# A change to a kernel

A Trainium2 kernel in raw Bass. Each change is traced through the code before it is run; then its result is given, and at the end why.

## The inputs

From the reference program:

~~~python
kernel_name = 'mk_gnn_resnorm_d4_gnn_r16_e4ee1d'
~~~

The reference program's inputs, by name, type and shape:

~~~text
x: float32 [6250, 64]
src: int32 [200000]
dst: int32 [200000]
edge_attr_16: float32 [200000, 16]
edge_attr_8: float32 [200000, 8]
edge_weight: float32 [200000]
L0_gnn_W_rad1: float32 [8, 64]
L0_gnn_b_rad1: float32 [64]
L0_gnn_W_rad2: float32 [64, 64]
L0_gnn_b_rad2: float32 [64]
L0_gnn_W_sph1: float32 [16, 64]
L0_gnn_b_sph1: float32 [64]
L0_gnn_W_sph2: float32 [64, 64]
L0_gnn_b_sph2: float32 [64]
L0_gnn_Wq: float32 [64, 64]
L0_gnn_Wk: float32 [64, 64]
L0_gnn_Wv: float32 [64, 64]
L2_gnn_W1: float32 [32, 68]
L2_gnn_b1: float32 [32]
L2_gnn_W2: float32 [6, 32]
L2_gnn_b2: float32 [6]
L3_gnn_W1: float32 [64, 64]
L3_gnn_b1: float32 [64]
L3_gnn_W2: float32 [64, 64]
L3_gnn_b2: float32 [64]
~~~

## The kernel

This version passes the check below. Parts that the changes do not touch are left out, as marked.

~~~python
import concourse.bass as bass
from concourse import mybir
from contextlib import ExitStack, nullcontext
import numpy as np
F32, BF16, I32, I16, U8 = mybir.dt.float32, mybir.dt.bfloat16, mybir.dt.int32, mybir.dt.int16, mybir.dt.uint8
ALU, ACT, AX = mybir.AluOpType, mybir.ActivationFunctionType, mybir.AxisListType
N_NODES, D = 6250, 64
N_EDGES = 200000
NB = 50
NL = N_NODES // NB
TE = 125
NT = N_EDGES // TE
# ... lines 13 to 40 left out
def prepare(nc, io, tbl, key_rows, block_rows, sorted_rows, zeros, zeroed):
    with ExitStack() as ctx:
        sb = lambda name, shape, dt: ctx.enter_context(nc.sbuf_tensor(f"prep_{name}", shape, dt))
        sem = ctx.enter_context(Semaphores(nc))
# ... lines 45 to 55 left out
        with nc.Block() as blk:
# ... lines 57 to 78 left out
            def _(dve):
# ... lines 80 to 84 left out
                def split(which, block, read):
                    link(dve.tensor_copy(node[:], ends[:, which, :]))
                    if read:
                        dve.sem_inc(cols_read, 1)
                    link(dve.tensor_scalar(lane[:], node[:], 1.0 / NB, -0.49, ALU.mult, ALU.add))
                    link(dve.tensor_scalar(lane[:], lane[:], 12582912.0, None, ALU.add))
                    link(dve.tensor_scalar(lane[:], lane[:], 12582912.0, None, ALU.subtract))
                    link(dve.scalar_tensor_tensor(block[:], lane[:], -float(NB), node[:], ALU.mult, ALU.add))
                dve.wait_ge(cols_in, 48)
                split(0, block_d, True)
                link(dve.tensor_scalar(tbl[:, :, 0], lane[:], 1.0, None, ALU.add))
                link(dve.tensor_copy(tbl[:, :, 4], node[:]))
                split(1, block_s, True)
# ... lines 98 to 104 left out
                split(0, block_d, False)
                split(1, block_s, False)
# ... lines 107 to 109 left out
def sort_edges(nc, io, tbl, key_rows, block_rows, sorted_rows, zeros, zeroed, n_spilled):
    with ExitStack() as ctx:
        sb = lambda name, shape, dt: ctx.enter_context(nc.sbuf_tensor(f"sort_{name}", shape, dt))
        pb = lambda name, shape: ctx.enter_context(nc.psum_tensor(f"sort_{name}", shape, F32))
        sem = ctx.enter_context(Semaphores(nc))
# ... lines 115 to 117 left out
        before = sb("before", [TE, 2, TE], BF16)
# ... lines 119 to 157 left out
        step, hots, rows_read, hidden_ps = sem("step"), sem("hots"), sem("rows_read"), sem("hidden_ps")
# ... lines 159 to 161 left out
        padded, taken = sem.of_pool_dma("padded"), sem("taken")
        H = G // 2
        N_CONST = 16 * 12
        with nc.Block() as blk:
            @blk.sync
            def _(sp):
# ... lines 168 to 187 left out
                with sp.Fori(0, NG // 2 - 1) as it:
                    for u in two:
                        sp.wait_ge(rows_read, 2 * it + (u + 1))
                        sp.sem_inc(taken, 1)
                        sp.wait_ge(hidden_ps, 4 * it + (2 * u + 2))
                        sp.sem_inc(taken, 1)
                        loads(u, bass.ds((2 * it + (2 + u)) * (G * TE), G * TE))
            @blk.gpsimd
            def _(pool):
# ... lines 197 to 204 left out
                with pool.Fori(0, NG // 2) as it:
                    for u in two:
                        pool.wait_ge(rows_ready, 2 * it + (u + 1))
                        pool.sem_inc(taken, 1)
# ... lines 209 to 222 left out
            def _(act):
                act.wait_ge(const_in, N_CONST)
                def group(n, first):
                    u = 1 if first == 1 else n[1]
                    n = n[0]
                    for j in range(G):
                        if j in (1, 3):
                            h = j // 2
                            act.wait_ge(hidden_ps, 2 * n + (h + 1))
                            if h == 0 and first is None:
# ... lines 233 to 243 left out
            def _(pe):
# ... lines 245 to 248 left out
                def group(n, it, u, first):
# ... lines 250 to 256 left out
                    pe.wait_ge(hots, n + 1)
# ... lines 258 to 291 left out
            def _(dve):
# ... lines 293 to 296 left out
                def group_hots(g, it, u, first):
# ... lines 298 to 310 left out
                    dve.tensor_scalar(hot_dt[u][:], block_row[u][:], lane_col[0:NB, 0:1], None,
                                      ALU.is_equal).then_inc(hots, 1)
# ... lines 313 to 316 left out
                def places(g, it, u, done):
                    at = STEPS * g + 2 if done else STEPS * g + 1
# ... lines 319 to 346 left out
                    nxt(dve.tensor_tensor(spill_row[:], spill_ps[:, 0, :], spill_ps[:, 1, :], ALU.subtract))
                    nxt(dve.tensor_tensor(spill_row[:], spill_row[:], upto[:], ALU.add))
                    nxt(dve.scalar_tensor_tensor(spill_row[:], spill_row[:], float(N_SLOTS), slot_row[:],
                                                 ALU.add, ALU.subtract))
# ... lines 351 to 368 left out
                link(dve.tensor_scalar(pad_f[:], pad_f[:], 12582911.0, None, ALU.subtract), at + 4)
                dve.tensor_copy(n_spilled[:], pad_f[:])
def project(nc, tag, x, weights, out, ident, n_out):
    with ExitStack() as ctx:
        sb = lambda name, shape, dt: ctx.enter_context(nc.sbuf_tensor(f"{tag}_{name}", shape, dt))
        pb = lambda name, shape: ctx.enter_context(nc.psum_tensor(f"{tag}_{name}", shape, F32))
        sem = ctx.enter_context(Semaphores(nc))
# ... lines 376 to 380 left out
        taken = sem("taken")
        staged, turned, turned_sb, product, kept = (sem(n) for n in ("staged", "turned", "turned_sb", "product", "kept"))
        with nc.Block() as blk:
# ... lines 384 to 397 left out
            def _(pe):
                pe.sem_inc(kept, 2)
                with pe.Fori(0, NB // 2) as it:
                    for u in two:
                        pe.wait_ge(staged, 2 * it + (u + 1))
                        pe.sem_inc(taken, 1)
# ... lines 404 to 427 left out
                sp.dma_start(iota_f[:], io["iota"]).then_inc(loaded, 16)
                sp.wait_ge(loaded, 96)
            @blk.vector
            def _(dve):
                dve.wait_ge(loaded, 96)
                dve.tensor_scalar(iota1[:], iota_f[:], 1.0, None, ALU.add)
                dve.tensor_copy(ident16[:], ident[:])
def split_qkv(nc, qkv, q_parts, kv_parts, qkv_rows):
    with ExitStack() as ctx:
        sem = ctx.enter_context(Semaphores(nc))
        step, out = sem("step"), sem("qkv_out")
        with nc.Block() as blk:
            @blk.sync
            def _(sp):
                sp.dma_start(qkv_rows.rearrange("(p b) d -> p (b d)", b=NB), qkv[:].rearrange("p b d -> p (b d)"))\
                  .then_inc(out, 16)
                sp.wait_ge(out, 16)
            @blk.vector
            def _(dve):
                n = [0]
                def link(ins):
                    n[0] += 1
                    ins.then_inc(step, 1)
                    dve.wait_ge(step, n[0])
                def split(parts, whole):
                    for i in range(2):
                        link(dve.tensor_copy(parts[:, :, i, :], whole))
                        link(dve.tensor_tensor(whole, whole, parts[:, :, i, :], ALU.subtract))
                    dve.tensor_copy(parts[:, :, 2, :], whole)
                dve.wait_ge(out, 16)
                split(q_parts, qkv[:, :, 0:D])
                split(kv_parts, qkv[:, :, D:3 * D])
N_RP = NB // 2
QUADS = NB // 2
Q_LOAD = 5
S_LOAD = 2 * Q_LOAD
GROUP = D + 1
MW = 3 * GROUP + 1
N_QUADS = N_RP * QUADS
N_LOADS = N_QUADS // Q_LOAD
def build_graph(nc, sorted_rows, q_parts, kv_parts, iota1, ident16, node_sums, w_all, hot_rows, src_rows, counts,
                counts_t):
    QW, SUM, KEPT = 2, 4, 5
    RING = 5
    with ExitStack() as ctx:
        sb = lambda name, shape, dt: ctx.enter_context(nc.sbuf_tensor(f"graph_{name}", shape, dt))
        pb = lambda name, shape, dt=F32: ctx.enter_context(nc.psum_tensor(f"graph_{name}", shape, dt))
        sem = ctx.enter_context(Semaphores(nc))
        two = range(2)
        edges = [sb(f"edges{b}", [128, 2, S_LOAD, ROW], F32) for b in two]
        w_one = [sb(f"w_one{b}", [128, 2, S_LOAD, 2], F32) for b in two]
        hot_d = [sb(f"hot_d{b}", [128, 2, S_LOAD, 128], BF16) for b in two]
        hot_s = [sb(f"hot_s{b}", [128, 2, S_LOAD, 128], BF16) for b in two]
        hot_t = [sb(f"hot_t{b}", [128, 2, 2, S_LOAD, 128], HOT) for b in two]
        st_c = [sb(f"st_c{b}", [128, 2, S_LOAD, 128], U8) for b in two]
        st_t = [sb(f"st_t{b}", [128, S_LOAD, 2, 128], U8) for b in two]
        qw = sb("qw", [128, 4, D], F32)
        qwk = sb("qwk", [128, 4, D], F32)
        alpha = sb("alpha", [128, 32], F32)
        parts = [sb(f"parts{i}", [128, 4, MW], F32) for i in range(RING)]
        none = sb("none", [128, 2 * 128], BF16)
        ps_t = [pb(f"ps_t{u}", [128, 2, 2, 2, 128], BF16) for u in two]
        ps_c = [pb(f"ps_c{v}", [128, 2, 2, 128]) for v in two]
        ps_kv = [pb(f"ps_kv{u}", [128, 4, 128]) for u in two]
        ps_q = pb("ps_q", [128, 8, D])
        ps_o = pb("ps_o", [128, 4, 128])
        loaded = [sem(f"loaded{b}") for b in two]
        stored_d = [sem(f"stored_d{b}") for b in two]
        stored_s = [sem(f"stored_s{b}") for b in two]
# ... lines 497 to 504 stand in the diff
            body(None, QUADS, 0)
            with eng.Fori(0, N_RP // 2) as it:
                body(it, 2 * QUADS, QUADS)
        class Quad:
            def __init__(self, it, g):
                self.it, self.g = it, g
                self.n = g if it is None else 2 * QUADS * it + g
                self.j = g % Q_LOAD
                self.load = g // Q_LOAD
                self.b = self.load % 2
                self.sp = g % QUADS
                self.s = slice(2 * self.j, 2 * self.j + 2)
            def back(self, lag):
                return Quad(self.it, self.g - lag) if self.it is not None or self.g >= lag else None
            def pair(self):
                return self.g // QUADS if self.it is None else 2 * self.it + self.g // QUADS
            def rows(self):
                r = self.pair()
                return slice(2 * r, 2 * r + 2) if isinstance(r, int) else bass.ds(2 * r, 2)
            def loads_before(self, lag=0):
                m = self.load // 2 + 1 - lag
                return m if self.it is None else QUADS // Q_LOAD * self.it + m
            def src(self):
                h = self.load % (QUADS // Q_LOAD)
                return slice(h * S_LOAD, (h + 1) * S_LOAD)
        with nc.Block() as blk:
            @blk.sync
            def _(sp):
                def store(x):
                    b = x.b
                    sp.wait_ge(hots, x.n + Q_LOAD)
                    sp.sem_inc(taken, 1)
                    sp.dma_start(hot_rows[x.rows(), :, x.src(), :].rearrange("h p s d -> p h (s d)"),
                                 hot_d[b][:].rearrange("p h s d -> p h (s d)")).then_inc(stored_d[b], 16)
                    sp.wait_ge(turned_sb, x.n + Q_LOAD)
                    sp.sem_inc(taken, 1)
                    sp.dma_start(src_rows[x.rows(), :, x.src(), :].rearrange("h p s d -> p h (s d)"),
                                 hot_t[b][:, 1].rearrange("p h s d -> p h (s d)")).then_inc(stored_s[b], 16)
                    sp.wait_ge(counts_sb, 2 * x.n + 2 * Q_LOAD)
                    sp.sem_inc(taken, 1)
                    sp.dma_start(counts[x.rows(), :, x.src(), :].rearrange("h p s d -> p h (s d)"),
                                 st_c[b][:].rearrange("p h s d -> p h (s d)")).then_inc(stored_c[b], 16)
                    sp.dma_start(counts_t[x.src(), :, x.rows(), :].rearrange("s p h d -> p s (h d)"),
                                 st_t[b][:].rearrange("p s h d -> p s (h d)")).then_inc(stored_c[b], 16)
                def load(x):
                    if x.it is not None or x.load >= 2:
                        sp.wait_ge(qws, x.n - Q_LOAD)
                        sp.sem_inc(taken, 1)
                        sp.wait_ge(weights_kept, (x.load - 1) if x.it is None else
                                   2 * QUADS // Q_LOAD * x.it + (x.load - 1))
                        sp.sem_inc(taken, 1)
                    sp.dma_start(edges[x.b][:].rearrange("r h s c -> r h (s c)"),
                                 by_slot[x.rows(), :, x.src(), :].rearrange("h r s c -> r h (s c)"))\
                      .then_inc(loaded[x.b], 16)
                def body(it, count, base):
                    for i in range(0, count, Q_LOAD):
                        x = Quad(it, base + i)
                        if (old := x.back(2 * Q_LOAD)) is not None:
                            store(old)
                        load(x)
                over(sp, body)
                for lag in (2, 1):
                    store(Quad(None, N_QUADS - lag * Q_LOAD))
                for b, n in ((0, (N_LOADS + 1) // 2), (1, N_LOADS // 2)):
                    sp.wait_ge(stored_d[b], 16 * n)
                    sp.wait_ge(stored_s[b], 16 * n)
                    sp.wait_ge(stored_c[b], 32 * n)
            @blk.gpsimd
            def _(pool):
                def keep_weights(x):
                    pool.wait_ge(loaded[x.b], 16 * x.loads_before())
# ... lines 576 to 585 stand in the diff
                    if x.j == 0:
                        pool.wait_ge(weights_kept, x.load + 1 if x.it is None else
# ... lines 588 to 618 stand in the diff
                    act.wait_ge(turned, x.n + 1)
                    if x.j == 0 and (x.it is not None or x.load >= 2):
                        act.wait_ge(looked, x.n - Q_LOAD)
                        act.wait_ge(stored_s[x.b], 16 * x.loads_before(1))
                    act.activation(hot_t[x.b][:, :, :, x.s, :].rearrange("p e t v d -> p e t (v d)"),
                                   ps_t[x.g % 2][:].rearrange("p e t v d -> p e t (v d)"),
                                   ACT.Copy).then_inc(turned_sb, 1)
                def keep_counts(x, v):
                    act.wait_ge(counted, 2 * x.n + (v + 1))
                    if x.j == 0 and v == 0 and (x.it is not None or x.load >= 2):
                        act.wait_ge(stored_c[x.b], 32 * x.loads_before(1))
                    act.activation(st_c[x.b][:, :, 2 * x.j + v, :], ps_c[v][:, 0], ACT.Copy)
                    act.activation(st_t[x.b][:, 2 * x.j + v, :, :], ps_c[v][:, 1], ACT.Copy).then_inc(counts_sb, 1)
                def body(it, count, base):
                    for i in range(count):
                        x = Quad(it, base + i)
                        turn(x)
                        for v in two:
                            keep_counts(x, v)
                over(act, body)
            @blk.tensor
            def _(pe):
                def transposes(x):
                    pe.wait_ge(hots, x.n + 1)
                    if x.it is not None or x.g >= 2:
                        pe.wait_ge(turned_sb, x.n - 1)
                    for t in two:
                        for v in two:
                            for e, hot in enumerate((hot_d, hot_s)):
                                last = nc.tensor.transpose(ps_t[x.g % 2][:, e, t, v], hot[x.b][:, t, 2 * x.j + v],
                                                           ident16[:])
                    last.then_inc(turned, 1)
                def count(x):
                    for v in two:
                        if x.it is not None or x.g >= 1:
                            pe.wait_ge(counts_sb, 2 * x.n + (v - 1))
                        for t in two:
                            dst, src = (hot[x.b][:, t, 2 * x.j + v] for hot in (hot_d, hot_s))
                            nc.tensor.matmul(ps_c[v][:, 1, t], dst, src, start=True, stop=True, skip_group_check=True)
                            last = nc.tensor.matmul(ps_c[v][:, 0, t], src, dst, start=True, stop=True,
                                                    skip_group_check=True)
                        last.then_inc(counted, 1)
                def look_up(x):
                    u = x.g % 2
                    pe.wait_ge(turned_sb, x.n + 1)
                    if x.it is not None or x.g >= 1:
                        pe.wait_ge(qws, x.n)
                    if x.it is not None or x.g >= 2:
                        pe.wait_ge(msgs, x.n - 1)
                    for t in two:
                        d = x.pair()
                        q = q_parts[:, 2 * d + t] if isinstance(d, int) else \
                            q_parts[:, bass.ds(2 * d + t, 1)].rearrange("p a i d -> p (a i) d")
                        for v in two:
                            s = 2 * x.sp + v
                            d_t, s_t = (hot_t[x.b][0:NL, e, t, 2 * x.j + v] for e in two)
                            for i in range(3):
                                nc.tensor.matmul(ps_q[:, 2 * t + v], d_t, q[:, i], start=i == 0, stop=i == 2,
                                                 skip_group_check=True)
                            for i in range(3):
                                last = nc.tensor.matmul(ps_kv[u][:, 2 * t + v], s_t, kv_parts[:, s, i], start=i == 0,
                                                        stop=i == 2, skip_group_check=True)
                    last.then_inc(looked, 1)
                def add_up(x):
                    p16 = parts[x.g % RING][:].bitcast(BF16)
                    pe.wait_ge(rests, x.n + 1)
                    if x.sp == 0 and (x.it is not None or x.g >= QUADS):
                        pe.wait_ge(added, x.pair())
                    if x.sp == 0:
                        nc.tensor.matmul(ps_o[:, 0:2].rearrange("p t c -> p (t c)"), none[:, 0:128], none[:],
                                         start=True, stop=True, skip_group_check=True)
                    for t in two:
                        for v in two:
                            for i in (2, 1, 0):
                                width = GROUP + 1 if i == 2 else GROUP
                                first = 2 * i * GROUP + 1
                                last = nc.tensor.matmul(ps_o[:, t, 0:width], hot_d[x.b][:, t, 2 * x.j + v],
                                                        p16[:, 2 * t + v, first:first + 2 * width - 1:2],
                                                        start=False, stop=True,
                                                        skip_group_check=True)
                    last.then_inc(summed, 1)
                def body(it, n, base):
                    for i in range(n):
                        x = Quad(it, base + i)
                        transposes(x)
                        count(x)
                        if (old := x.back(1)) is not None:
                            look_up(old)
                        if (old := x.back(SUM)) is not None:
                            add_up(old)
                pe.wait_ge(cleared, 1)
                over(pe, body)
                look_up(Quad(None, N_QUADS - 1))
                for g in range(N_QUADS - SUM, N_QUADS):
                    add_up(Quad(None, g))
            @blk.vector
            def _(dve):
                def one_hots(x):
                    if x.j == 0:
                        dve.wait_ge(loaded[x.b], 16 * x.loads_before())
                        if x.it is not None or x.load >= 2:
                            dve.wait_ge(summed, x.n - Q_LOAD)
                            dve.wait_ge(stored_d[x.b], 16 * x.loads_before(1))
                    for e, hot in enumerate((hot_d, hot_s)):
                        lanes = edges[x.b][:, :, x.s, DST_LANE + e]
                        last = dve.tensor_tensor(hot[x.b][:, :, x.s, :],
                                                 iota1[:].unsqueeze(1).unsqueeze(1).to_broadcast([128, 2, 2, 128]),
                                                 lanes.unsqueeze(3).to_broadcast([128, 2, 2, 128]), ALU.is_equal)
                    last.then_inc(hots, 1)
                def q_times_w(x):
                    dve.wait_ge(looked, x.n + 1)
                    if x.it is not None or x.g >= 1:
                        dve.wait_ge(products, x.n)
                    dve.tensor_tensor(qw[:].rearrange("p (t v) d -> p t v d", t=2),
                                      ps_q[:, 0:4].rearrange("p (t v) d -> p t v d", t=2),
                                      edges[x.b][:, :, x.s, 0:D], ALU.mult).then_inc(qws, 1)
                def times_k(x):
                    dve.wait_ge(qws, x.n + 1)
                    if x.it is not None or x.g >= 1:
                        dve.wait_ge(alphas, x.n)
                    dve.tensor_tensor(qwk[:], ps_kv[x.g % 2][:, :, 0:D], qw[:], ALU.mult).then_inc(products, 1)
                def sum_heads(x):
                    dve.wait_ge(products, x.n + 1)
                    if x.it is not None or x.g >= 1:
                        dve.wait_ge(msgs, x.n)
                    dve.tensor_reduce(alpha[:], qwk[:].rearrange("p b (a c) -> p (b a) c", c=8), AX.X, ALU.add)\
                       .then_inc(alphas, 1)
                def message(x):
                    dve.wait_ge(alphas, x.n + 1)
                    if x.it is not None or x.g >= RING:
                        dve.wait_ge(summed, x.n - (RING - 1))
                    dve.tensor_tensor(parts[x.g % RING][:, :, 0:D].rearrange("p b (a c) -> p b a c", c=8),
# ... lines 751 to 756 stand in the diff
                def step(x, new):
                    if new:
                        one_hots(x)
                    if (last := x.back(KEPT)) is not None and last.sp == QUADS - 1:
                        add_sums(last)
# ... lines 762 to 769 stand in the diff
                        times_k(now)
                def body(it, count, base):
                    for i in range(count):
                        step(Quad(it, base + i), True)
                over(dve, body)
                for g in range(N_QUADS, N_QUADS + KEPT):
                    step(Quad(None, g), False)
YB = NB + 1
def spill_messages(nc, io, sorted_rows, qkv_rows, y_rows, y_sb, n_spilled, ident):
    YW = D + 2
    with ExitStack() as ctx:
        sb = lambda name, shape, dt: ctx.enter_context(nc.sbuf_tensor(f"spill_{name}", shape, dt))
        pb = lambda name, shape, dt=F32: ctx.enter_context(nc.psum_tensor(f"spill_{name}", shape, dt))
        sem = ctx.enter_context(Semaphores(nc))
        edges = sb("edges", [TE, ROW], F32)
        before = sb("before", [TE, TE], F32)
        lane_col = sb("lane_col", [TE, 1], F32)
        zeros = sb("zeros", [TE, YB * YW], F32)
        dst_at, src_at, to = sb("dst_at", [TE, 1], I32), sb("src_at", [TE, 1], I32), sb("to", [TE, 1], I32)
        of_dst, of_src = sb("of_dst", [TE, 3 * D], F32), sb("of_src", [TE, 3 * D], F32)
        same, earlier = sb("same", [TE, TE], F32), sb("earlier", [TE, TE], F32)
        seen, spare = sb("seen", [TE, 1], F32), sb("spare", [TE, 1], F32)
        qw, alpha = sb("qw", [TE, D], F32), sb("alpha", [TE, 8], F32)
        msg = sb("msg", [TE, YW], F32)
        total = sb("total", [TE, YW], F32)
        ps_id, ps_sum = pb("ps_id", [128, 512]), pb("ps_sum", [128, 512])
        const, cleared, loaded, ids = (sem(n) for n in ("const", "cleared", "loaded", "ids"))
        row_ids, matched, summed, ready = (sem(n) for n in ("row_ids", "matched", "summed", "ready"))
        rows, added = sem.of_pool_dma("spill_rows"), sem.of_pool_dma("spill_added")
        step, taken, y_in = sem("step"), sem("taken"), sem("y_in")
        with nc.Block() as blk:
            @blk.sync
            def _(sp):
                n = sp.value_load(n_spilled[0:1, 0:1], min_val=1, max_val=NT + 1)
                sp.dma_start(before[:], io["tri"][0:TE, 0:TE]).then_inc(const, 16)
                sp.dma_start(lane_col[:], io["lanes"][0:TE, :]).then_inc(const, 16)
                sp.wait_ge(cleared, 1)
                sp.dma_start(y_rows.rearrange("(p b) c -> p (b c)", b=YB), zeros[:]).then_inc(const, 16)
                with sp.Fori(0, n) as t:
                    sp.wait_ge(added, 16 * t)
                    sp.sem_inc(taken, 1)
                    sp.dma_start(edges[:], sorted_rows[bass.ds(N_SLOTS + t * TE, TE), :]).then_inc(loaded, 16)
                sp.wait_ge(added, 16 * n)
                sp.sem_inc(taken, 1)
                sp.dma_start(y_sb, y_rows[0:N_NODES, :].rearrange("(p b) c -> p (b c)", b=NB)).then_inc(y_in, 16)
                sp.wait_ge(y_in, 16)
            @blk.gpsimd
            def _(pool):
                n = pool.value_load(n_spilled[0:1, 0:1], min_val=1, max_val=NT + 1)
                pool.memset(zeros[:], 0.0).then_inc(cleared, 1)
                pool.wait_ge(const, 48)
                with pool.Fori(0, n) as t:
                    pool.wait_ge(ids, t + 1)
                    pool.sem_inc(taken, 1)
                    pool.indirect_dma_start(out=of_dst[:], out_offset=None, in_=qkv_rows,
                                            in_offset=bass.IndirectOffsetOnAxis(dst_at[:, 0:1], 0)).then_inc(rows, 16)
                    pool.indirect_dma_start(out=of_src[:], out_offset=None, in_=qkv_rows,
                                            in_offset=bass.IndirectOffsetOnAxis(src_at[:, 0:1], 0)).then_inc(rows, 16)
                    pool.wait_ge(ready, t + 1)
                    pool.sem_inc(taken, 1)
                    pool.indirect_dma_start(out=y_rows, out_offset=bass.IndirectOffsetOnAxis(to[:, 0:1], 0),
                                            in_=total[:], in_offset=None, compute_op=ALU.add).then_inc(added, 16)
                    pool.wait_ge(added, 16 * t + 16)
            @blk.tensor
            def _(pe):
                n = pe.value_load(n_spilled[0:1, 0:1], min_val=1, max_val=NT + 1)
                with pe.Fori(0, n) as t:
                    pe.wait_ge(loaded, 16 * t + 16)
                    nc.tensor.matmul(ps_id[0:TE, 0:TE], edges[:, DST:DST + 1].to_broadcast([TE, TE]),
                                     ident[0:TE, 0:TE], start=True, stop=True).then_inc(row_ids, 1)
                    pe.wait_ge(matched, t + 1)
                    nc.tensor.matmul(ps_sum[0:TE, 0:YW], same[:], msg[:], start=True, stop=True).then_inc(summed, 1)
            @blk.vector
            def _(dve):
                n = dve.value_load(n_spilled[0:1, 0:1], min_val=1, max_val=NT + 1)
                dve.wait_ge(const, 48)
                with dve.Fori(0, n) as t:
# ... lines 847 to 858 left out
                    link(dve.scalar_tensor_tensor(spare[:], lane_col[:], float(N_NODES), edges[:, DST:DST + 1],
                                                  ALU.add, ALU.subtract))
# ... lines 861 to 872 left out
                    dve.wait_ge(summed, t + 1)
# ... lines 874 to 896 left out
def layer_norm(nc, tag, x, add, scale, tmp, out=None, out_rows=None):
    with ExitStack() as ctx:
# ... lines 899 to 904 left out
        with nc.Block() as blk:
            @blk.vector
            def _(dve):
# ... lines 908 to 915 left out
                link(dve.tensor_tensor(x[:], x[:], wide(mean), ALU.subtract))
# ... lines 917 to 926 left out
            if out_rows is not None:
# ... lines 928 to 932 left out
def spread(nc, tag, n_passes, matrix, gather, scatter, io, sorted_rows, rows, y_rows, n_spilled,
           ident, xs, parts, sums, y_sb, post_vector, post_scalar, before_vector=None):
# ... lines 935 to 938 left out
    with ExitStack() as ctx:
        sb = lambda name, shape, dt: ctx.enter_context(nc.sbuf_tensor(f"{tag}_{name}", shape, dt))
        pb = lambda name, shape, dt=F32: ctx.enter_context(nc.psum_tensor(f"{tag}_{name}", shape, dt))
        sem = ctx.enter_context(Semaphores(nc))
# ... lines 943 to 947 left out
        before = sb("before", [TE, TE], F32)
# ... lines 949 to 959 left out
        summed, ready, added, y_in = sem("summed"), sem("ready"), sem.of_pool_dma(f"{tag}_added"), sem("y_in")
        row_done, row_kept, step, taken = sem("row_done"), sem("row_kept"), sem("step"), sem("taken")
# ... lines 962 to 966 left out
        with nc.Block() as blk:
            @blk.sync
            def _(sp):
# ... lines 970 to 973 left out
                with passes(sp) as k:
                    sp.wait_ge(xs_ready, k + 1)
                    sp.sem_inc(taken, 1)
# ... lines 977 to 979 left out
                    with sp.Fori(0, n) as t:
                        sp.wait_ge(added, (k * n + t) * 16)
                        sp.sem_inc(taken, 1)
                        sp.dma_start(edges[:], sorted_rows[bass.ds(N_SLOTS + t * TE, TE), :]).then_inc(got, 16)
                    sp.wait_ge(added, (k * n + n) * 16)
                    sp.sem_inc(taken, 1)
# ... lines 986 to 989 left out
            def _(pool):
                n = count(pool)
                pool.memset(zeros[:], 0.0).then_inc(cleared, 1)
                with passes(pool) as k:
                    pool.wait_ge(table, 32 * k + 32)
                    pool.sem_inc(taken, 1)
                    with pool.Fori(0, n) as t:
                        pool.wait_ge(ids, k * n + t + 1)
                        pool.sem_inc(taken, 1)
# ... lines 999 to 1002 left out
                        pool.sem_inc(taken, 1)
                        pool.indirect_dma_start(out=y_rows, out_offset=bass.IndirectOffsetOnAxis(to[:, 0:1], 0),
                                                in_=total[:], in_offset=None, compute_op=ALU.add).then_inc(added, 16)
                        pool.wait_ge(added, (k * n + t) * 16 + 16)
            @blk.scalar
            def _(act):
                def load(r, u):
# ... lines 1010 to 1022 left out
                for u in two:
                    load(u, u)
                with passes(act) as k:
                    with act.Fori(0, N2) as r2:
                        for u in two:
                            done_with(k, r2, u)
                            load(2 * r2 + (2 + u), u)
                    for u in two:
                        done_with(k, N2, u)
                        load(u, u)
# ... lines 1033 to 1037 left out
            def _(pe):
                n = count(pe)
                pe.sem_inc(row_done, B_ROW)
                with passes(pe) as k:
                    def dst_rows(r2):
                        for u in two:
                            r = 2 * r2 + u
                            pe.wait_ge(row_kept, k * NB + r)
                            for h in two:
                                for by in (cast_a, cast_v):
                                    pe.wait_ge(by, (k * NB + r) * 2 + (h + 1))
                                for s in range(HR):
                                    b = h * HR + s
                                    last = nc.tensor.matmul(ps[u][:, 0:3 * D], cast[u][h][0:NL, s, :],
                                                            parts[:, b].rearrange("p i d -> p (i d)"),
# ... lines 1053 to 1055 left out
                    pe.sem_inc(taken, 1)
                    with pe.Fori(0, N2 // 2) as r2:
                        dst_rows(r2)
                    with pe.Fori(0, n) as t:
# ... lines 1060 to 1063 left out
                        nc.tensor.matmul(ps_sum[0:TE, 0:D], same[:], msg[:], start=True, stop=True).then_inc(summed, 1)
# ... lines 1065 to 1067 left out
            def _(dve):
                n = count(dve)
                dve.wait_ge(const, 32)
                if before_vector is not None:
# ... lines 1072 to 1080 left out
                with passes(dve) as k:
# ... lines 1082 to 1090 left out
                    with dve.Fori(0, n) as t:
# ... lines 1092 to 1105 left out
                        link(dve.scalar_tensor_tensor(spare[:], lane_col[:], float(N_NODES), id_col, ALU.add,
                                                      ALU.subtract))
# ... lines 1108 to 1112 left out
                        dve.wait_ge(summed, m + 1)
# ... lines 1114 to 1124 left out
        self.eng, self.sem, self.k, self.size, self.n = eng, sem, k, size, 0
# ... lines 1126 to 1129 left out
def to_parts(link, dve, parts, whole, rest):
    link(dve.tensor_copy(parts[:, :, 0, :], whole[:]))
    link(dve.tensor_tensor(rest[:], whole[:], parts[:, :, 0, :], ALU.subtract))
    link(dve.tensor_copy(parts[:, :, 1, :], rest[:]))
    link(dve.tensor_tensor(parts[:, :, 2, :], rest[:], parts[:, :, 1, :], ALU.subtract))
# ... lines 1135 to 1139 left out
def smooth(nc, io, sorted_rows, rows, y_rows, n_spilled, ident, x, out, dinv, xs, parts, y_sb, w_all, hot_rows,
# ... lines 1141 to 1146 left out
    RING = 5
    ADD = 2
    SPILL_AT, LATE, TWICE = 1, 3, 23
    assert TWICE - LATE + 2 * (PAIRS - TWICE) == PAIRS - 1
    ZB = 3
    with ExitStack() as ctx:
        sb = lambda name, shape, dt: ctx.enter_context(nc.sbuf_tensor(f"smooth_{name}", shape, dt))
        pb = lambda name, shape, dt=F32: ctx.enter_context(nc.psum_tensor(f"smooth_{name}", shape, dt))
        sem = ctx.enter_context(Semaphores(nc))
# ... lines 1156 to 1159 left out
        msg = [sb(f"msg{c}", [128, CHUNK, D], F32) for c in range(RING)]
        rest = [sb(f"rest{c}", [128, CHUNK, D], F32) for c in range(RING)]
        last_part = [sb(f"last_part{c}", [128, CHUNK, D], BF16) for c in range(RING)]
# ... lines 1163 to 1167 left out
        before = sb("before", [TE, TE], F32)
# ... lines 1169 to 1180 left out
        looked, scaled, w_kept, firsts, rests = (sem(n) for n in ("looked", "scaled", "w_kept", "firsts", "rests"))
        chunk_done, sums_kept = sem("chunk_done"), sem("sums_kept")
        step, normed, rooted, posted, taken = (sem(n) for n in ("step", "normed", "rooted", "posted", "taken"))
        const, cleared, ids, row_ids, matched = (sem(n) for n in ("const", "cleared", "ids", "row_ids", "matched"))
        summed, ready = sem("summed"), sem("ready")
        table, got, fetched, added, y_in = (sem.of_pool_dma(f"smooth_{n}") for n in ("table", "got", "fetched", "added", "y_in"))
# ... lines 1187 to 1191 left out
        high = lambda a: a[:].bitcast(BF16)[:, :, 1::2]
        with nc.Block() as blk:
            @blk.sync
            def _(sp):
                sp.dma_start(before[:], io["tri"][0:TE, 0:TE]).then_inc(const, 16)
                sp.dma_start(lane_col[:], io["lanes"][0:TE, :]).then_inc(const, 16)
                def load(row, c):
# ... lines 1199 to 1204 left out
                for c in range(N_CHUNKS):
                    load(slice(0, 1), c)
                for k in range(PASSES):
                    with sp.Fori(1 if k == 0 else 0, NB) as r:
                        for c in range(N_CHUNKS):
                            sp.wait_ge(chunk_done, N_CHUNKS * r + (N_CHUNKS * (k * NB - 1) + c + 1))
                            sp.sem_inc(taken, 1)
                            load(bass.ds(r, 1), c)
            @blk.gpsimd
            def _(pool):
# ... lines 1215 to 1217 left out
                for k in range(PASSES):
# ... lines 1219 to 1224 left out
                    with pool.Fori(0, n) as t:
# ... lines 1226 to 1228 left out
                        pool.sem_inc(taken, 1)
                        pool.tensor_copy(from_at[:], edges[:, SRC:SRC + 1]).then_inc(ids, 1)
                        pool.wait_ge(ids, m + 1)
                        pool.sem_inc(taken, 1)
# ... lines 1233 to 1236 left out
                        pool.sem_inc(taken, 1)
                        pool.indirect_dma_start(out=y_rows, out_offset=bass.IndirectOffsetOnAxis(to[:, 0:1], 0),
                                                in_=total[:], in_offset=None, compute_op=ALU.add).then_inc(added, 16)
                        pool.wait_ge(added, m * 16 + 16)
                        pool.sem_inc(taken, 1)
# ... lines 1242 to 1245 left out
            def _(act):
                def chunk(k, p, u, c):
# ... lines 1248 to 1251 left out
                    if not (k == 0 and isinstance(p, int) and u == 0):
                        act.wait_ge(chunk_done, number - (RING - 1))
# ... lines 1254 to 1298 left out
            def _(pe):
                n = spills(pe)
                def look_up(k, p, u, c):
# ... lines 1302 to 1307 left out
                    for h in two:
                        if not (isinstance(number, int) and number < 2):
                            pe.wait_ge(scaled, 2 * number + (h - 3))
                        for i in range(HALF):
                            b = h * HALF + i
                            for j in range(3):
                                last = nc.tensor.matmul(ps_l[g % 2][h][:, i * D:(i + 1) * D], src[c][0:NL, b, :],
                                                        parts[k % 2][:, c * CHUNK + b, j, :], start=j == 0,
                                                        stop=j == 2, skip_group_check=True)
                        last.then_inc(looked, 1)
                def add_up(k, p, u, c):
# ... lines 1319 to 1321 left out
                    pe.wait_ge(rests, number + 1)
                    if c == 0 and not (isinstance(row, int) and row < 2):
                        pe.wait_ge(sums_kept, row - 1)
                    for i in range(CHUNK):
                        for j, part in enumerate((high(msg[c]), high(rest[c]), last_part[c][:])):
# ... lines 1327 to 1342 left out
                for k in range(PASSES):
                    for p in range(LATE):
                        pair(k, p)
                        if p == SPILL_AT:
                            with pe.Fori(0, n) as t:
# ... lines 1348 to 1352 left out
                                nc.tensor.matmul(ps_sum[0:TE, 0:D], same[:], spilled[:], start=True,
                                                 stop=True).then_inc(summed, 1)
# ... lines 1355 to 1359 left out
            def _(dve):
# ... lines 1361 to 1364 left out
                link(dve.tensor_copy(parts[0][:, :, 0, :], xs[:]))
                link(dve.tensor_tensor(out[:], xs[:], parts[0][:, :, 0, :], ALU.subtract))
                link(dve.tensor_copy(parts[0][:, :, 1, :], out[:]))
                link(dve.tensor_tensor(parts[0][:, :, 2, :], out[:], parts[0][:, :, 1, :], ALU.subtract))
                dve.sem_inc(posted, PAIRS)
                def post(k, p):
# ... lines 1371 to 1385 left out
                    for u in two:
                        last = dve.scalar_tensor_tensor(z[:, u, :], z[:, u, :], row(dinv, u), row_x(x, u), ALU.mult,
                                                        ALU.subtract)
# ... lines 1389 to 1396 left out
                    link(dve.tensor_scalar(shrink[:], norm[:], GAMMA * LAM, 0.0, ALU.subtract, ALU.max))
# ... lines 1398 to 1416 left out
                    to_part = lambda j: parts[(k + 1) % 2][:, b, j, :]
                    link(dve.tensor_copy(to_part(0), xs[:, b, :]))
                    yield
                    link(dve.tensor_tensor(left[:], xs[:, b, :], to_part(0), ALU.subtract))
# ... lines 1421 to 1423 left out
                    link(dve.tensor_tensor(to_part(2), left[:], to_part(1), ALU.subtract))
# ... lines 1425 to 1437 left out
                def pair(k, p, by_row, at_once, let_go, ahead):
                    for u in two:
                        beside = by_row[u]
                        for c in range(N_CHUNKS):
                            number = N_CHUNKS * row_of(k, p, u) + c
                            if (u, c) in let_go:
                                beside.held = False
                            dve.wait_ge(scaled, 2 * number + 2)
                            dve.tensor_tensor(rest[c][:], msg[c][:], high(msg[c]), ALU.subtract).then_inc(firsts, 1)
                            beside.go(at_once)
                            dve.wait_ge(firsts, number + 1)
                            dve.tensor_tensor(last_part[c][:], rest[c][:], high(rest[c]), ALU.subtract)\
                               .then_inc(rests, 1)
                            beside.go(at_once)
                            if c == 0 and u == 0:
                                ahead.end()
                        if by_row[0] is not by_row[1]:
                            beside.end()
                    by_row[1].end()
                for k in range(PASSES):
                    none = Beside(iter(()))
                    pair(k, 0, (none, none), 0, (), Beside(post(k - 1, PAIRS - 1)) if k > 0 else none)
                    for p in range(1, LATE):
                        pair(k, p, (none, none), 0, (), none)
                        if p == SPILL_AT:
                            with dve.Fori(0, n) as t:
# ... lines 1464 to 1475 left out
                                link(dve.scalar_tensor_tensor(spare[:], lane_col[:], float(N_NODES), id_col, ALU.add,
                                                              ALU.subtract))
# ... lines 1478 to 1482 left out
                                dve.wait_ge(summed, m + 1)
# ... lines 1484 to 1487 left out
                    with dve.Fori(LATE, TWICE) as p:
                        beside = Beside(post(k, p - LATE))
                        pair(k, p, (beside, beside), 1, ((1, 0),), none)
# ... lines 1491 to 1494 left out
def coefficients(nc, io, x, tmp, coeff):
    P, HD2 = 6, 32
    M = N_NODES * D
    with ExitStack() as ctx:
        sb = lambda name, shape, dt=F32: ctx.enter_context(nc.sbuf_tensor(f"coeff_{name}", shape, dt))
        pb = lambda name, shape: ctx.enter_context(nc.psum_tensor(f"coeff_{name}", shape, F32))
        sem = ctx.enter_context(Semaphores(nc))
# ... lines 1502 to 1509 left out
        with nc.Block() as blk:
# ... lines 1511 to 1540 left out
            def _(dve):
# ... lines 1542 to 1546 left out
                link(dve.tensor_scalar(tmp[:], x[:], mean[:, 0:1], None, ALU.subtract))
# ... lines 1548 to 1566 left out
                link(dve.tensor_scalar(e[:], e[:], top[:, 0:1], None, ALU.subtract))
# ... lines 1568 to 1571 left out
def polynomial(nc, shared, x, result, dis, coeff, xs, parts, sums, y_sb, rest, counts_t):
    with ExitStack() as ctx:
        first = ctx.enter_context(Semaphores(nc))("first")
        now = ctx.enter_context(nc.sbuf_tensor("coeff_now", [NL, 1], F32))
        def before_vector(dve):
# ... lines 1577 to 1579 left out
            to_parts(link, dve, parts, xs, rest)
        def post_vector(dve, k, post):
# ... lines 1582 to 1587 left out
            to_parts(link, dve, parts, xs, rest)
        spread(nc, "poly", 5, counts_t, DST, SRC, *shared, xs, parts, sums, y_sb, post_vector,
               lambda act, k, post: None, before_vector)
def convolve(nc, tag, shared, h, bias, relu, dinv, xs, parts, sums, y_sb, rest, counts):
    with ExitStack() as ctx:
        first = ctx.enter_context(Semaphores(nc))("first")
        def before_vector(dve):
            link = Chain(dve, first, 0, 0)
            link(dve.tensor_tensor(xs[:], h[:], wide(dinv), ALU.mult))
            to_parts(link, dve, parts, xs, rest)
# ... lines 1598 to 1607 left out
        spread(nc, tag, 1, counts, SRC, DST, *shared, xs, parts, sums, y_sb, post_vector,
# ... lines 1609 to 1620 left out
def build(nc, io, out):
# ... lines 1622 to 1631 left out
    with ExitStack() as ctx:
# ... lines 1633 to 1663 left out
        parts = sb("parts", [NL, NB, 3, D], BF16)
# ... lines 1665 to 1675 left out
        with ExitStack() as smoothing:
            parts2 = sb("parts2", [NL, NB, 3, D], BF16, smoothing)
            smooth(nc, *shared, x, hh, dinv1, xs, (parts, parts2), y_sb, w_all, hot_rows, src_rows)
        layer_norm(nc, "ln1", x, hh[:], 1.0, rest)
        coefficients(nc, io, x, rest, coeff)
        polynomial(nc, shared, x, hh, dis2, coeff, xs, parts, sums, y_sb, rest, counts_t)
# ... lines 1682 to 1684 left out
        convolve(nc, "conv1", shared, hh, bias3[0], True, dinv3, xs, parts, sums, y_sb, rest, counts)
        project(nc, "conv2_of", hh, w3[1][:], sums, ident, D)
        convolve(nc, "conv2", shared, sums, bias3[1], False, dinv3, xs, parts, hh, y_sb, rest, counts)
# ... lines 1688 to 1710 left out
~~~

## The check

Each version is built for the chip and then run in the instruction-level simulator with its race detector on. The run must end, and the outputs must be finite and agree with the reference within bounds. A version can fail by a data race, a semaphore race, a deadlock, NaN or inf, wrong values, a read of memory that it has not written, or a refusal by the build. The simulator fills memory that was never written with NaN and refuses most reads of bytes that still belong to an earlier tile.

## Change 1, to the kernel above

~~~diff
--- before.py
+++ after.py
@@ -497,8 +497,8 @@
         stored_c = [sem(f"stored_c{b}") for b in two]
         hots, turned, turned_sb, counted, counts_sb = (sem(n) for n in ("hots", "turned", "turned_sb", "counted", "counts_sb"))
         looked, qws, products, alphas, msgs = (sem(n) for n in ("looked", "qws", "products", "alphas", "msgs"))
-        weights_kept, first_rests, rests, summed, added = (
-            sem(n) for n in ("weights_kept", "first_rests", "rests", "summed", "sums_added"))
+        weights_kept, ones_kept, first_rests, rests, summed, added = (
+            sem(n) for n in ("weights_kept", "ones_kept", "first_rests", "rests", "summed", "sums_added"))
         taken, cleared = sem("taken"), sem("cleared")
         by_slot = sorted_rows[0:N_SLOTS, :].rearrange("(h r s) c -> h r s c", r=CAP, s=NB)
         def over(eng, body):
@@ -576,10 +576,8 @@
                     pool.sem_inc(taken, 1)
                     pool.tensor_copy(w_all[:, x.rows(), x.src()], edges[x.b][:, :, :, W])
                     pool.tensor_copy(w_one[x.b][:], edges[x.b][:, :, :, W:W + 2]).then_inc(weights_kept, 1)
-                def split(x, beside):
+                def keep_ones(x):
                     p = parts[x.g % RING]
-                    p16 = p[:].bitcast(BF16)
-                    high = lambda i: p16[:, :, 2 * i * GROUP + 1:2 * (i + 1) * GROUP:2]
                     if x.it is not None or x.g >= RING:
                         pool.wait_ge(summed, x.n - (RING - 1))
                         pool.sem_inc(taken, 1)
@@ -588,31 +586,18 @@
                                      2 * QUADS // Q_LOAD * x.it + (x.load + 1))
                         pool.sem_inc(taken, 1)
                     pool.tensor_copy(p[:, :, D:MW:MW - 1 - D].rearrange("p (t v) c -> p t v c", t=2),
-                                     w_one[x.b][:, :, x.s, :]).then_inc(first_rests, 1)
-                    if beside is not None:
-                        pool.wait_ge(hots, beside + 1)
-                        pool.sem_inc(taken, 1)
-                    pool.wait_ge(msgs, x.n + 1)
-                    pool.sem_inc(taken, 1)
-                    pool.wait_ge(first_rests, 2 * x.n + 1)
-                    pool.sem_inc(taken, 1)
-                    pool.tensor_tensor(p[:, :, GROUP:2 * GROUP], p[:, :, 0:GROUP], high(0), ALU.subtract)\
-                        .then_inc(first_rests, 1)
-                    pool.wait_ge(first_rests, 2 * x.n + 2)
-                    pool.sem_inc(taken, 1)
-                    pool.tensor_tensor(p[:, :, 2 * GROUP:3 * GROUP], p[:, :, GROUP:2 * GROUP], high(1), ALU.subtract)\
-                        .then_inc(rests, 1)
+                                     w_one[x.b][:, :, x.s, :]).then_inc(ones_kept, 1)
                 def body(it, count, base):
                     for i in range(count):
                         x = Quad(it, base + i)
                         if x.j == 0:
                             keep_weights(x)
                         if (old := x.back(SUM)) is not None:
-                            split(old, x.n)
+                            keep_ones(old)
                 pool.memset(none[:], 0.0).then_inc(cleared, 1)
                 over(pool, body)
                 for g in range(N_QUADS, N_QUADS + SUM):
-                    split(Quad(None, g - SUM), None)
+                    keep_ones(Quad(None, g - SUM))
             @blk.scalar
             def _(act):
                 def turn(x):
@@ -751,6 +736,18 @@
                                       ps_kv[x.g % 2][:, :, D:2 * D].rearrange("p b (a c) -> p b a c", c=8),
                                       alpha[:].rearrange("p (b a) -> p b a", b=4).unsqueeze(3)
                                       .to_broadcast([128, 4, 8, 8]), ALU.mult).then_inc(msgs, 1)
+                def first_rest(x):
+                    p = parts[x.g % RING]
+                    dve.wait_ge(ones_kept, x.n + 1)
+                    dve.wait_ge(msgs, x.n + 1)
+                    dve.tensor_tensor(p[:, :, GROUP:2 * GROUP], p[:, :, 0:GROUP],
+                                      p[:].bitcast(BF16)[:, :, 1:2 * GROUP:2], ALU.subtract).then_inc(first_rests, 1)
+                def second_rest(x):
+                    p = parts[x.g % RING]
+                    dve.wait_ge(first_rests, x.n + 1)
+                    dve.tensor_tensor(p[:, :, 2 * GROUP:3 * GROUP], p[:, :, GROUP:2 * GROUP],
+                                      p[:].bitcast(BF16)[:, :, 2 * GROUP + 1:4 * GROUP:2], ALU.subtract)\
+                       .then_inc(rests, 1)
                 def add_sums(x):
                     dve.wait_ge(summed, x.n + 1)
                     dve.tensor_copy(node_sums[:, x.rows(), :], ps_o[0:NL, 0:2, 0:D + 2]).then_inc(added, 1)
@@ -762,8 +759,12 @@
                     old = x.back(QW + 1)
                     if old is not None and (new or old.g < N_QUADS):
                         sum_heads(old)
+                    if (done := x.back(SUM)) is not None and (new or done.g < N_QUADS):
+                        first_rest(done)
                     if (now := x.back(QW)) is not None and (new or now.g < N_QUADS):
                         q_times_w(now)
+                    if done is not None and (new or done.g < N_QUADS):
+                        second_rest(done)
                     if old is not None and (new or old.g < N_QUADS):
                         message(old)
                     if now is not None and (new or now.g < N_QUADS):
~~~

### Trace

1. Diff inventory.
 - Hunk 1 adds semaphore `ones_kept`.
 - Hunks 2 and 3 turn Pool's `split` into `keep_ones`. Its one copy writes columns of `parts[x.g % RING]` and increments `ones_kept`. The Pool waits on `hots`, `msgs` and `first_rests` go, and so do both subtractions. The callers are renamed.
 - Hunk 4 adds `first_rest` and `second_rest` on Vector, touching `parts`, `ones_kept`, `msgs`, `first_rests` and `rests`.
 - Hunk 5 places `first_rest(done)` before `q_times_w(now)` and `second_rest(done)` after it, with `done = x.back(4)`.

2. Column arithmetic. D = 64, GROUP = 65, MW = 196. The Pool slice `D:MW:MW - 1 - D` has step 131 and gives columns 64 and 195. `message` writes 0..63. `first_rest` reads 0..64 and the BF16 slice `1:130:2`, which is 65 high halves of fp32 columns 0..64. It writes 65..129. `second_rest` reads 65..129 and BF16 `131:260:2`, the high halves of the same columns, and writes 130..194. The old `high(0)` and `high(1)` expand to the same slices. With i = 2, `add_up` starts at 261 and takes 66 elements, ending at BF16 index 391, the high half of column 195. All 196 columns have a writer.

3. Are the operands legal on Vector? Both subtractions have two SBUF inputs of shape [128, 4, 65], fp32 and BF16, with output in SBUF. All start at partition 0, so the Vector hang clause on different start quadrants is not met. `smooth` issues the same fp32-minus-high-half form on Vector. The other unit, `keep_ones`, stays in SBUF, so Pool never touches PSUM.

4. Read after write in `first_rest(x)`. Columns 0..63 come from `message(x)`, covered by `dve.wait_ge(msgs, x.n + 1)`. Column 64 comes from Pool, covered by `dve.wait_ge(ones_kept, x.n + 1)`. Both semaphores have one incrementing instruction per quad, in queue order. `second_rest` waits `first_rests >= x.n + 1`. `first_rests` is now raised once per quad, by Vector alone, so the old 2n counts are gone with their waits. PE waits `rests >= x.n + 1`. Column 195, written by Pool, reaches PE through `ones_kept`, then Vector, then `rests`.

5. Slot reuse with RING = 5. For x = 5, `message(5)` waits `summed >= 1`, so `add_up(0)` has finished reading slot 0. Vector issues `first_rest(5)` after that, so its writes to 65..129 are covered too. Pool's `keep_ones(5)` waits `summed >= 1` for itself. For n = 300 the value is 296, meaning quad 295 is added, and 295 shares the slot. Groups run over 25..74 inside the loop and 50 is a multiple of 5, so `x.g % RING` keeps its phase over iterations.

6. First Vector trips. Step 3: `sum_heads(0)`, no `done`, `q_times_w(1)`, `message(0)`, `times_k(1)`. Step 4: `one_hots(4)`, `sum_heads(1)`, `first_rest(0)` needing `msgs` 1 and `ones_kept` 1, `q_times_w(2)`, `second_rest(0)`, `message(1)`. Message 0 was issued one step earlier, so no wait looks forward on its own queue.

7. Can the engines lock? At step s, PE's `add_up(s-4)` waits for `rests` s-3 from Vector step s. Before that, Vector needs `looked` s-1, given by `look_up(s-2)` at PE step s-1. It also needs `ones_kept` s-3 from Pool iteration s. If s is a load boundary, Pool first waits for `loaded`. The load waits `qws >= s - 5`, met at Vector step s-4, and its preceding store waits for `hots` s-5, `turned_sb` s-5 and `counts_sb` 2s-10, all earlier. `one_hots(s)` waits `summed >= s - 5`, from PE step s-2. `add_sums(s-5)` stands before the subtractions and waits for `summed` s-4 from PE step s-1. PE's `added` wait at step s is answered by it. No cycle.

8. The tail. N_QUADS = 625. The last loop body ends at 25 + 550 + 49 = 624. Pool's tail handles 621..624, so `ones_kept` reaches 625. Vector steps 625..628 give `done` 621..624, and step 629 has `done.g` = 625, which the guard excludes while `add_sums(624)` still runs. `message(624)` is at step 627, before `first_rest(624)` at 628. PE's closing `add_up` calls are all fed.

9. What did the removed waits also order? The `hots` wait guarded none of Pool's operands. The `first_rests` wait did one hidden thing: it made Pool observe its own copy out of `w_one` as finished. Now `keep_weights(n)` overwrites `w_one[x.b]`, last read by `keep_ones(n-6)`. For n = 10: `keep_ones(4)` in iteration 8 reads `w_one0`, `keep_ones(5)` in iteration 9 reads `w_one1`, then iteration 10 writes `w_one0`. Does another chain cover it? The load for n = 10 waits `qws >= 5`, from Vector step 6, where `first_rest(2)` saw only `ones_kept` 3. Quad 4 is not covered by a semaphore. What is left is queue order, a write after a read.

10. Does queue order suffice for that? The Trainium skill's GPSIMD engine reference says each core starts the next instruction as it finishes its share of the last, and warns only when partitions belong to a different core. Both copies span the same 128 partitions of `w_one`, so each core reads its own 16 and later writes its own 16. The hazard is ordered per core, with `keep_ones(5)` and the `w_all` copy between. The skill does not say how the race detector treats a same-engine write after read. This stays a residual risk.

11. Other reuse on Pool: `edges` is read only by `keep_weights`, whose `weights_kept` increment still gates the reload. The read of `w_one` after its write is held by `pool.wait_ge(weights_kept, ...)`: quad 21 seen from it = 0 has its load 4 and value 5, which is correct. The `Semaphores` class is in lines left out; one more name is a small growth.

12. Weighing. Values, slots, counts and progress agree with the old arithmetic. The riskiest new access is Vector's read of column 64 from Pool, closed by `dve.wait_ge(ones_kept, x.n + 1)`. The one loose end is the reuse of `w_one` on Pool's own queue, which per-core order protects. The forecast is a pass, with a data race as the alternative.

Verdict before the run: it passes the check (chance of passing: 74 in 100).

### Result

The version failed with a data race.

~~~text
RaceCondition: Single-core race (core 0)
WRITE(graph_w_one0) without proper synchronization with prior op READ(graph_w_one0) which is Pool instruction #1622, but this WRITE is only synchronized with Pool instructions through #1621.
Prior Instruction I-1861 :  PL TensorCopy out=[dt.float32@graph_parts3_set+64:[[784, 128], [196, 4], [131, 2]]] in=[dt.float32@graph_w_one0_set+12:[[40, 128], [20, 2], [1, 4]]]  update:S[ones_kept]++1
Current Instruction I-1871 :  PL TensorCopy out=[dt.float32@graph_w_one0_set:[[40, 128], [1, 40]]] in=[dt.float32@graph_edges0_set+66:[[1400, 128], [70, 20], [1, 2]]]  update:S[weights_kept]++1
~~~

## Trying a fix

Step 9 found it. The flagged read has offset 12 and `parts3`, so `j` = 3, which fits quad 3, just past `ones_kept` 3; the `w_one0` write at n = 10 is unordered after it. `keep_weights` must wait on `ones_kept` itself, covering quad 4 too.

~~~diff
--- before.py
+++ after.py
@@ -576,4 +576,7 @@
                     pool.sem_inc(taken, 1)
                     pool.tensor_copy(w_all[:, x.rows(), x.src()], edges[x.b][:, :, :, W])
+                    if x.it is not None or x.load >= 2:
+                        pool.wait_ge(ones_kept, x.n - SUM)
+                        pool.sem_inc(taken, 1)
                     pool.tensor_copy(w_one[x.b][:], edges[x.b][:, :, :, W:W + 2]).then_inc(weights_kept, 1)
                 def keep_ones(x):
~~~

At iteration n, Pool has issued `keep_ones` for quads 0 to n - 5, so `ones_kept` reaches n - 4 and the wait cannot lock. It covers the last reader, quad n - 6, and leaves no issued increment uncounted. At n = 10 it asks for 6 and covers quads 3 and 4. `x.n` continues across loop iterations. The remaining risk is a second race hidden by this one, likely small since slot reuse is held by `summed`. Chance of passing: 88 in 100.

The patched version passed the check.

The pass confirms that a completion wait in `keep_weights` clears the reported race and locks nothing in the simulator; it was not run on a chip. The wait adds slightly more order than needed: `x.n - SUM` also covers quad n - 5, which reads the other `w_one` buffer, so the `w_one` copy no longer overlaps that quad's `keep_ones`. By the code, `x.n - Q_LOAD` already reaches the last reader. On a chip, by the per-core order described below, the patch protects nothing that was not already ordered; it supplies the order that the race detector asks for. Both subtractions stay on Vector.

## Why change 1 failed

The rule that decides, taken from the message, is that queue order on Pool does not count: the later WRITE must be synchronized with the completion of the earlier Pool READ.

In the passing kernel Pool's `pool.wait_ge(first_rests, 2 * x.n + 1)`, placed after the copy out of `w_one`, supplied that completion. The change removed it.

On a chip only the checker objects. Both copies start at partition 0, and the GPSIMD skill page has each core finish its share of an instruction before starting the next, so no core overwrites partitions another still reads (not run).

The trace in hindsight. Step 12 went wrong. Step 9 had found the uncovered reuse, and step 10, with "each core reads its own 16 and later writes its own 16", still kept it as a residual risk. Step 12 then discounted it as a reuse "which per-core order protects" and forecast a pass. That answers the chip, while the forecast concerned a race detector.

The printed code shows same-engine write-after-read waits. `q_times_w` waits `dve.wait_ge(products, x.n)` before overwriting `qw`, which `times_k` reads on the same Vector queue. `times_k` and `sum_heads` wait on `alphas` and `msgs` for `qwk` and `alpha` likewise. With a removed wait that had ordered exactly this pair, a race was the better forecast.

Step 9 named only quad 4, though its own count of 3 leaves quad 3 open as well. Step 11 cites quad 21 for a `weights_kept` wait, yet that wait stands under `if x.j == 0` and quad 21 has j = 1; quad 20's wait covers it.

To carry over. When work leaves an engine and its self-waits go with it, find each buffer that the engine still reads and later rewrites, and require that the completion of its last reader reach the rewrite, by the engine's own wait or an explicit drain, or by a chain of waits through other engines. Queue order on Pool may spare the chip but does not satisfy this race detector.
